# A change to a kernel

A Trainium2 kernel in raw Bass. Each change is traced through the code before it is run; then its result is given, and at the end why.

## The inputs

From the reference program:

~~~python
kernel_name = 'mk_adaln_d1_jaxref_r4_f0587b'
_drawn_inputs = setup_inputs
def setup_inputs(seed: int=0):
    np.random.seed(seed)
    _w = jnp.asarray
    def _L0_attn_setup():
        import jax, jax.numpy as jnp
        import numpy as np
        B, S, E, H, P = (2, 512, 256, 16, 512)
        HD = E // H
        key = jax.random.key(seed)
        ks = jax.random.split(key, 10)
        std = E ** (-0.5)
        x = jax.random.normal(ks[0], (B, S, E), jnp.float32)
        Wq = jax.random.normal(ks[1], (E, E), jnp.float32) * std
        Wk = jax.random.normal(ks[2], (E, E), jnp.float32) * std
        Wv = jax.random.normal(ks[3], (E, E), jnp.float32) * std
        Wo = jax.random.normal(ks[4], (E, E), jnp.float32) * std
        rel_key = jax.random.normal(ks[5], (P, HD), jnp.float32) * 0.02
        z = jnp.zeros((E,), jnp.float32)
        return {'x': x, 'Wq': Wq, 'bq': z, 'Wk': Wk, 'bk': z, 'Wv': Wv, 'bv': z, 'Wo': Wo, 'bo': z, 'rel_key': rel_key}
    _L0_attn_in = _L0_attn_setup()
    def _L0_ffn_setup():
        import jax, jax.numpy as jnp
        import numpy as np
        B, S, D, O, E, K = (2, 512, 256, 256, 8, 2)
        key = jax.random.key(seed)
        ks = jax.random.split(key, 6)
        def w(k, shape, fan_in):
            return jax.random.normal(k, shape, jnp.float32) * fan_in ** (-0.5)
        return {'x': jax.random.normal(ks[0], (B, S, D), jnp.float32), 'gate_w': w(ks[1], (E, D), D), 'gate_b': jnp.zeros((E,), jnp.float32), 'w1': w(ks[2], (E, D, O), D), 'b1': jnp.zeros((E, O), jnp.float32), 'w2': w(ks[3], (E, O, O), O), 'b2': jnp.zeros((E, O), jnp.float32), 'w3': w(ks[4], (E, O, O), O), 'b3': jnp.zeros((E, O), jnp.float32)}
    _L0_ffn_in = _L0_ffn_setup()
    _L0_c = _w((lambda *s: np.random.randn(*s).astype(np.float32) * 0.05)(4, 256))
    _L0_wmod = _w((lambda *s: np.random.randn(*s).astype(np.float32) * 0.05)(256, 6 * 256) * 256 ** (-0.5))
    _d = {'L0_attn_x': _L0_attn_in['x'], 'L0_attn_Wq': _L0_attn_in['Wq'], 'L0_attn_bq': _L0_attn_in['bq'], 'L0_attn_Wk': _L0_attn_in['Wk'], 'L0_attn_bk': _L0_attn_in['bk'], 'L0_attn_Wv': _L0_attn_in['Wv'], 'L0_attn_bv': _L0_attn_in['bv'], 'L0_attn_Wo': _L0_attn_in['Wo'], 'L0_attn_bo': _L0_attn_in['bo'], 'L0_attn_rel_key': _L0_attn_in['rel_key'], 'L0_ffn_gate_w': _L0_ffn_in['gate_w'], 'L0_ffn_gate_b': _L0_ffn_in['gate_b'], 'L0_ffn_w1': _L0_ffn_in['w1'], 'L0_ffn_b1': _L0_ffn_in['b1'], 'L0_ffn_w2': _L0_ffn_in['w2'], 'L0_ffn_b2': _L0_ffn_in['b2'], 'L0_ffn_w3': _L0_ffn_in['w3'], 'L0_ffn_b3': _L0_ffn_in['b3'], 'L0_c': _L0_c, 'L0_wmod': _L0_wmod}
    _x0 = _d['L0_attn_x']
    _d['L0_attn_x'] = jax.random.normal(jax.random.fold_in(jax.random.key(seed), 1), (4, 2048, 256), dtype=_x0.dtype)
    del _x0
    return _d
def setup_inputs(seed=0):
    import zlib
    import numpy as np
    out = dict(_drawn_inputs(seed))
    spreads = {'L0_attn_bq': (0.0, 2.0),
     'L0_attn_bk': (0.0, 2.0),
     'L0_attn_bv': (0.0, 0.305),
     'L0_attn_bo': (0.0, 0.323),
     'L0_ffn_gate_b': (0.0, 0.611),
     'L0_ffn_b1': (0.0, 2.0),
     'L0_ffn_b2': (0.0, 2.0),
     'L0_ffn_b3': (0.0, 0.8)}
    factors = {'L0_attn_rel_key': 53.731, 'L0_ffn_w1': 2.689}
    for name, (base, spread) in spreads.items():
        noise = np.random.default_rng([zlib.crc32(name.encode()), seed]).standard_normal(out[name].shape)
        drawn = base * np.exp(spread * noise) if base else spread * noise
        out[name] = jnp.asarray(drawn.astype(out[name].dtype))
    for name, factor in factors.items():
        out[name] = (out[name] * factor).astype(out[name].dtype)
    return out
~~~

## The kernel

This version passes the check below. Parts that the changes do not touch are left out, as marked.

~~~python
from contextlib import ExitStack
import concourse.bass as bass
from concourse import mybir
ALU = mybir.AluOpType
ACT = mybir.ActivationFunctionType
AX = mybir.AxisListType
F32 = mybir.dt.float32
F16 = mybir.dt.float16
U32 = mybir.dt.uint32
B, S, E = 4, 2048, 256
H, D, W = 16, 16, 512
P = 128
NB = S // P
EH = E // P
HH = 8
CH = 512
CPB = S // CH
NX = 8
EPS = 1e-5
TL = 2 * P
HALVES = 2
# ... lines 22 to 24 left out
G = 4
NJ = W // P + 1
MASK = 30000.0
LOWEST = -60000.0
REL0 = P + W - 1
# ... lines 30 to 35 stand in the diff
    def __enter__(self):
# ... lines 37 to 41 left out
    def sb(self, name, shape, dt=F32):
        return self.ctx.enter_context(self.nc.sbuf_tensor(f"{self.tag}_{name}", shape, dt))
    def ps(self, name, shape):
        return self.ctx.enter_context(self.nc.psum_tensor(f"{self.tag}_{name}", shape, F32))
    def sem(self, name):
        self.taken.append(self.nc.alloc_semaphore(name=f"{self.tag}_{name}"))
        return self.taken[-1]
    def sems(self, name, n):
        return [self.sem(f"{name}{i}") for i in range(n)]
# ... lines 51 to 64 stand in the diff
        self.bq, self.bk, self.r0 = (a.sb(n, [P, EH]) for n in ("bq", "bk", "r0"))
        self.bv = a.sb("bv", [P, E])
        self.x = a.sb("x", [P, 2, CH // P, E])
        self.weights, self.biases, self.x_first = a.sem("weights"), a.sem("biases"), a.sems("x_first", 2)
def load_keys(sp, io, dst, n, done):
    for u in range(2):
# ... lines 71 to 76 stand in the diff
                 io["s_v"][b * NB + j].rearrange("p h d -> p (h d)")).then_inc(att.kv_in[j], 16)
# ... lines 78 to 84 stand in the diff
    for part in range(2):
        for u in range(2):
# ... lines 87 to 100 stand in the diff
        e_c = a.sb("e_c", [P, EH, B])
        den = a.sb("den", [P, EH, B])
        rec = a.sb("rec", [P, EH, B])
# ... lines 104 to 112 stand in the diff
        rell = a.sb("rell", [D, RELW], F16)
        after = a.sb("after", [G, TABW], F16)
# ... lines 115 to 118 left out
        pool_step, act_exp, dve_step = a.sem("pool_step"), a.sem("act_exp"), a.sem("dve_step")
# ... lines 120 to 122 left out
        with nc.Block() as block:
# ... lines 124 to 152 left out
            def _(pool):
                n = [1]
                def link(ins):
                    n[0] += 1
                    ins.then_inc(pool_step, 1)
                    pool.wait_ge(pool_step, n[0])
                pool.memset(keep["ident"][:, :], 0.0)
# ... lines 160 to 165 stand in the diff
                                   fill=1.0, base=0, pattern=[[-1, P]], channel_multiplier=1)
                link(pool.affine_select(out=keep["ident"][:, :], in_=keep["ident"][:, :], compare_op=ALU.not_equal,
# ... lines 168 to 173 stand in the diff
                                            pattern=[[-D, G]], channel_multiplier=1))
                    link(pool.affine_select(out=rows, in_=rows, compare_op=ALU.is_ge, fill=0.0, base=D - 1,
                                            pattern=[[D, G]], channel_multiplier=-1))
                for n in range(1, NX):
                    last = pool.memset(keep["iota8"][:, n:n + 1], float(n))
                last.then_inc(pool_step, 1)
                pool.memset(att.which[:, :, :], MASK).then_inc(att.made, 1)
                pool.wait_ge(att.made, 1)
                pool.affine_select(out=att.which[:, :, :], in_=att.which[:, :, :], compare_op=ALU.is_equal,
# ... lines 183 to 189 stand in the diff
                act.activation(e_c[:, :, :], cT[:, :, :], ACT.Exp, scale=-1.0).then_inc(act_exp, 1)
            @block.vector
            def _(dve):
                n = [0]
                def link(ins):
                    n[0] += 1
                    ins.then_inc(dve_step, 1)
                    dve.wait_ge(dve_step, n[0])
# ... lines 198 to 220 left out
                link(dve.scalar_tensor_tensor(out=keep["gates"][:, :, :, :].rearrange("p k b e -> p (k b e)"),
                                              in0=sgn[:, :, :, :].rearrange("p k b e -> p (k b e)"), scalar=-1.0,
                                              in1=flat(raw),
                                              op0=ALU.add, op1=ALU.mult))
                for b in range(B):
                    dve.wait_ge(rows_ready, b + 1)
                    dve.tensor_copy(keep["rows_b"][:, 0, b, :], pg[b][:, 0, :])
                    dve.tensor_scalar(keep["rows_b"][:, 1, b, :], pg[b][:, 1, :], 1.0, None, ALU.add)
# ... lines 229 to 256 left out
def phase_project(nc, io, keep, memory, prj, att):
    with memory as a:
        JT = CH // P
# ... lines 260 to 265 left out
        xn = a.sb("xn", [P, 2, JT, E])
# ... lines 267 to 275 stand in the diff
        weights, biases, x_first, x_in = prj.weights, prj.biases, prj.x_first, a.sems("x_in", 2)
        xn_done, tp_done, hT_done = (a.sems(n, 2) for n in ("xn_done", "tp_done", "hT_done"))
# ... lines 278 to 284 stand in the diff
            a.sems(n, 4) for n in ("qp_done", "qf_done", "hi_done", "lo_done", "hi_out", "lo_out"))
        vp_done, vx_done, vx_out = (a.sems(n, 2) for n in ("vp_done", "vx_done", "vx_out"))
        xv = io["x"].rearrange("b (c j p) e -> (b c) p j e", j=JT, p=P)
        NK = B * CPB
# ... lines 289 to 295 stand in the diff
                def load_x(it):
# ... lines 297 to 310 left out
                for it in range(NK):
                    if it + 3 < NK:
                        load_x(it + 3)
                    if it + 1 < NK:
                        low_input(it + 1)
# ... lines 316 to 327 stand in the diff
                def norm(it):
# ... lines 329 to 414 left out
            def _(pe):
# ... lines 416 to 448 left out
                for it in range(NK):
                    if it + 1 < NK:
                        turn(it + 1)
# ... lines 452 to 458 stand in the diff
                            rows = slice(part * D, (part + 1) * D)
                            sp.wait_ge(done[n], it + 1)
                            sp.dma_start(io["s_q" if n < 2 else "s_k"][it * JT:(it + 1) * JT, n % 2, rows].rearrange("j d h t -> (d h) j t"),
                                         buf[:, n, :].rearrange("p (j t) -> p j t", t=P)).then_inc(out[n], 16)
                    for n in range(2):
                        sp.wait_ge(vx_done[n], it + 1)
# ... lines 465 to 471 stand in the diff
                        for n in range(2):
# ... lines 473 to 478 stand in the diff
                for n in range(4):
                    sp.wait_ge(hi_out[n], NK * 16)
# ... lines 481 to 492 stand in the diff
    RING = 2 * JT
    near = lambda i, j: i - j < NJ
# ... lines 495 to 504 left out
        for at, j in enumerate(js):
# ... lines 506 to 510 left out
    def token_steps(n, first):
# ... lines 512 to 519 left out
        if 0 <= n - 4 < NBLK and (n - 4) % JT == JT - 1:
# ... lines 521 to 528 stand in the diff
        maxima = max_steps(n + AHEAD) if n + AHEAD < NBLK else []
        places = [place_time(n % NB, j, part) for j in range(n % NB + 1) for part in range(3)] if 0 <= n < NBLK else [1.0]
# ... lines 531 to 541 left out
        for share, kind, at, s in sorted(line, key=lambda s: s[:3]):
# ... lines 543 to 554 left out
    last_max = {}
# ... lines 556 to 562 left out
        score, weigh, bank, step = (f or skip for f in (score, weigh, bank, step))
# ... lines 564 to 585 left out
    order(score=lambda n, j, k, t: take(("scores", t, k)),
# ... lines 587 to 593 stand in the diff
        mrow = a.sb("mrow", [H, 2, P], F16)
        on = a.sb("on", [P, 4, P])
        wog, gbo = a.sb("wog", [P, 2, EH, E]), a.sb("gbo", [P, 2, E])
        gw, gbias = a.sb("gw", [P, EH, NX]), a.sb("gbias", [P, NX])
        before, ones = a.sb("before", [P, P]), a.sb("ones", [P, P])
        x = a.sb("x", [P, 4, E])
        rs, at, aT = a.sb("rs", [P, H]), a.sb("at", [P, E]), a.sb("aT", [P, EH, P])
# ... lines 601 to 606 left out
        both, so_far = a.sb("both", [P, JT, NX]), a.sb("so_far", [P, JT + 1, NX])
        top, topf = a.sb("top", [P, JT, 8]), a.sb("topf", [P, JT, 8])
        topi = a.sb("topi", [P, JT, 8], U32)
        sums, rsum = a.sb("sums", [P, JT]), a.sb("rsum", [P, JT])
# ... lines 611 to 618 stand in the diff
        step_full, step_done, on_done = a.sem("step_full"), a.sem("step_done"), a.sem("on_done")
        x_in, x1_done, x1_out, xb_done = a.sems("x_in", 4), a.sem("x1_done"), a.sems("x1_out", 4), a.sem("xb_done")
        wo_in, wog_done, token_step, var_done, root_step, ln_done, h_step = (
            a.sem(n) for n in ("wo_in", "wog_done", "token_step", "var_done", "root_step", "ln_done", "h_step"))
        sh_done, ex_done, both_done, row_done = (
            a.sem(n) for n in ("sh_done", "ex_done", "both_done", "row_done"))
        h_out = a.sems("h_out", 2)
        NW = 3 * 16
        def pair_over(eng, k):
            eng.wait_ge(pair_done[k % 2], k // 2 + 1)
# ... lines 629 to 638 stand in the diff
                    if n >= 4:
# ... lines 640 to 650 left out
                def step(n):
                    if n == -AHEAD:
# ... lines 653 to 656 left out
                        sp.dma_start(gbias[:, :], io["gate_b"].partition_broadcast(P)).then_inc(weights, 16)
                        for eh in range(EH):
# ... lines 659 to 664 stand in the diff
                    if n + SLOTS - 1 < NBLK:
# ... lines 666 to 673 left out
                    if 0 <= n - 2 < NBLK:
                        store_x1(n - 2)
# ... lines 676 to 684 stand in the diff
                            load_kv(b + 1, j)
                order(step=step)
                for s in range(4):
                    sp.wait_ge(x1_out[s], NBLK // 4 * 16)
            @block.gpsimd
# ... lines 690 to 698 stand in the diff
                    pool.tensor_tensor(wog[:, b % 2], wog[:, b % 2], gate.unsqueeze(1).broadcast_to([P, EH, E]), ALU.mult)
                    pool.tensor_tensor(gbo[:, b % 2, :], gbo[:, b % 2, :], gate, ALU.mult).then_inc(wog_done, 1)
# ... lines 701 to 724 left out
                    pool.tensor_tensor(row, row, keep["rows_b"][:, 1, b, :], ALU.mult).then_inc(h_step, 1)
                    pool.wait_ge(h_step, n * 3 + 2)
                    pool.tensor_tensor(row, row, keep["rows_b"][:, 0, b, :], ALU.add).then_inc(h_step, 1)
# ... lines 728 to 749 left out
                def step(n):
# ... lines 751 to 763 stand in the diff
                                pair_over(pool, last_pair(n - 1))
                            expand(n + SLOTS - 1)
# ... lines 766 to 774 left out
            def _(dve):
# ... lines 776 to 781 left out
                def link(ins):
                    links[0] += 1
                    ins.then_inc(token_step, 1)
# ... lines 785 to 799 stand in the diff
                def bank(number, behind, kind, n, j=0, r=0):
                    if kind in ("near", "far"):
                        return maxima(number, behind, kind, n, j, r)
# ... lines 803 to 809 stand in the diff
                        dve.tensor_copy(mrow[:, n % 2, :], full[0:H, 0:P]).then_inc(step_done, 1)
                    if kind == "norm":
                        heads = full[:, :].rearrange("p (h r) -> p h r", r=2 * D)
# ... lines 813 to 860 left out
                        dve.tensor_copy(keep["row"][:, blocks, :], keep["rowf"][:, blocks, :]).then_inc(row_done, 1)
# ... lines 862 to 865 left out
                def weigh(n, j, k):
# ... lines 867 to 869 left out
                    if n:
                        dve.wait_ge(step_full, number_of[("norm", n - 1)] + 1)
                    dve.tensor_copy(on[:, :, :], po[:, :, :]).then_inc(on_done, 1)
                order(bank=bank, weigh=weigh)
            @block.scalar
# ... lines 875 to 881 stand in the diff
                        act.activation(pt[:, k % 2, :, t * 64:t * 64 + 64].rearrange("p h (x c) -> p x h c", x=2),
                                       full[:, :, :].rearrange("p x (h c) -> p x h c", c=XQ), ACT.Exp, scale=SCALE).then_inc(p_done[t], 1)
                    else:
                        act.activation(pt[:, k % 2].rearrange("p (e h) c -> p e h c", e=2)[:, :, 4 * t:4 * t + 4],
                                       full[:, :, :].rearrange("p e (h c) -> p e h c", c=P), ACT.Exp, scale=SCALE).then_inc(p_done[t], 1)
# ... lines 887 to 891 left out
# ... lines 892 to 897 stand in the diff
                        if what == "scores":
                            pe.wait_ge(p_done[which[0]], which[1] + 1)
# ... lines 900 to 951 stand in the diff
                    full = pk
                    if number:
                        pe.wait_ge(step_done, number)
# ... lines 955 to 980 left out
                    if kind == "logit":
                        pe.wait_ge(weights, NW)
                        pe.wait_ge(step_done, number_of[("turn_h", n * JT + JT - 1)] + 1)
                        for t in range(JT):
                            for k in range(EH):
                                last = pe.matmul(full[:, t * NX:(t + 1) * NX], hT[:, k, t, :], gw[:, k, :], start=(k == 0), stop=(k == EH - 1),
                                                 skip_group_check=True)
                    if kind == "count":
                        pe.wait_ge(both_done, n + 1)
                        for half, what in ((0, before), (1, ones)):
                            last = pe.matmul(full[:, half * JT * NX:(half + 1) * JT * NX], what[:, :], both[:, :, :].rearrange("p j n -> p (j n)"),
                                             start=True, stop=True, skip_group_check=True)
                    last.then_inc(step_full, 1)
# ... lines 994 to 1009 stand in the diff
                        pe.wait_ge(on_done, n)
# ... lines 1011 to 1017 stand in the diff
def phase_moe(nc, io, keep):
    JT = CH // P
    NC, NBLK, ROWS = B * CPB, B * NB, B * S // HALVES
    NH = 2 * ROWS // TL + NX - 1
    NT, HB = HALVES * NH, NBLK // HALVES
# ... lines 1023 to 1025 left out
    NW, SLOTS = 4, 8
    FETCH, LAG = NH + 4, 2
    with PhaseMemory(nc, "moe") as a:
# ... lines 1029 to 1032 left out
        back = a.sb("back", [P, NBLK, 2], U32)
        part, total = a.sb("part", [P, HB, 2]), a.sb("total", [P, HB, 2])
# ... lines 1035 to 1037 left out
        number, begun = a.sb("number", [1, NH, NX + 1]), a.sb("begun", [1, NH, NX + 1])
# ... lines 1039 to 1046 left out
        bank = [a.ps(f"bank{i}", [P, CH]) for i in range(8)]
        halves = lambda t: t[:, :].rearrange("p (j e) -> p j e", e=E)
        x = a.sb("x", [P, NBLK, E])
        space = w_f.rearrange("p n i k e -> p (n i k e)")
        got = space[:, 0:SLOTS * 2 * E].rearrange("p (s k e) -> p s k e", s=SLOTS, k=2)
        h = space[:, SLOTS * 2 * E:(SLOTS + 2) * 2 * E].rearrange("p (s e) -> p s e", e=E)
        weights, made = a.sem("weights"), a.sem("made")
# ... lines 1054 to 1063 left out
        with nc.Block() as block:
# ... lines 1065 to 1213 left out
                    dve.tensor_tensor(h[:, n % 4, :], h[:, n % 4, :], keep["gates"][:, 1, n // NB, :], ALU.mult).then_inc(gated, 1)
# ... lines 1215 to 1316 left out
            def _(pe):
# ... lines 1318 to 1336 left out
                for t in range(NT + 2):
# ... lines 1338 to 1356 left out
                    if 0 <= k < NT:
# ... lines 1358 to 1366 left out
                        last.then_inc(p3_full, 1)
# ... lines 1368 to 1376 stand in the diff
    "s_y0": ([2 * B * S // HALVES + (NX - 1) * TL, E], F32),
# ... lines 1378 to 1384 stand in the diff
    "row": ([P, B * NB, 2], U32), "rowf": ([P, B * NB, 2], F32), "probs": ([P, B * NB, 2], F32), "taken": ([P, HALVES, NX], F32),
# ... lines 1386 to 1388 left out
        io[name] = nc.dram_tensor(name, shape, dt).ap()
    with ExitStack() as ctx:
        keep = {name: ctx.enter_context(nc.sbuf_tensor(name, shape, dt)) for name, (shape, dt) in KEEP.items()}
        att, prj = PhaseMemory(nc, "att"), PhaseMemory(nc, "prj")
# ... lines 1393 to 1406 left out
    get = {name: _np.asarray(v) for name, v in inputs.items()}
# ... lines 1408 to 1418 left out
    arrays, io = {}, {}
# ... lines 1420 to 1422 left out
        io[name] = nc.dram_tensor(f"in_{name}", v.shape, _mybir.dt.from_np(v.dtype), kind="ExternalInput").ap()
# ... lines 1424 to 1427 left out
~~~

## The check

Each version is built for the chip and then run in the instruction-level simulator with its race detector on. The run must end, and the outputs must be finite and agree with the reference within bounds. A version can fail by a data race, a semaphore race, a deadlock, NaN or inf, wrong values, a read of memory that it has not written, or a refusal by the build. The simulator fills memory that was never written with NaN and refuses most reads of bytes that still belong to an earlier tile.

## Change 1, to the kernel above

~~~diff
--- before.py
+++ after.py
@@ -30,6 +30,11 @@
 RELW = REL0 + P + G - 2
 TABW = RELW - G + 1
 SLOTS, NG = 4, P // G
+HQ, VN = P // 2, D + 1
+WITHIN, ACROSS = range(5), range(5, 7)
+AHEAD = 2
+RINGK = NB + AHEAD
+QUADS, KQ_IN = 4, 8 * 16
 class PhaseMemory:
     def __init__(self, nc, tag):
         self.nc, self.tag, self.ctx, self.taken = nc, tag, ExitStack(), []
@@ -51,14 +56,19 @@
 class ForAttention:
     def __init__(self, a):
         self.kn = a.sb("kn", [P, NB, HH, P], F16)
-        self.vn = a.sb("vn", [P, NB, H, 2 * D])
+        self.vn = a.sb("vn", [P, NB, H, VN])
+        self.kq = a.sb("kq", [P, RINGK, QUADS, P], F16)
         self.qs = a.sb("qs", [P, SLOTS, 2, HH, P], F16)
         self.qe = a.sb("qe", [P, 2, H, P], F16)
         self.qz = a.sb("qz", [P, SLOTS, NG, H, G], F16)
         self.qx = a.sb("qx", [P, SLOTS, NG, H, G], F16)
+        self.qy = a.sb("qy", [P, 2, HQ // G, H, G], F16)
+        self.qq = a.sb("qq", [P, 2, QUADS, H // QUADS, HQ], F16)
         self.which = a.sb("which", [G, H, G], F16)
         self.made, self.built, self.spread = a.sem("made"), a.sem("built"), a.sem("spread")
+        self.lower = a.sem("lower")
         self.kv_in, self.qs_in, self.qe_in = a.sems("kv_in", NB), a.sems("qs_in", SLOTS), a.sems("qe_in", 2)
+        self.kq_in = a.sems("kq_in", RINGK)
 class ForProjection:
     def __init__(self, a):
         self.wq, self.wk, self.wv = (a.sb(n, [P, EH, E]) for n in ("wq", "wk", "wv"))
@@ -71,6 +81,11 @@
         for r, rows in ((0, 2 * D), (2 * D, D)):
             sp.dma_start(dst[64 * u + r:64 * u + r + rows].rearrange("r h t -> r (h t)"),
                          io["s_k"][n, u, 0:rows].rearrange("r h t -> r (h t)")).then_inc(done, 16)
+def load_quads(sp, io, att, m):
+    for row in range(0, P, D):
+        u, v = row // (2 * D) % 2, row // D % 2
+        sp.dma_start(att.kq[row:row + D, m % RINGK].rearrange("d c t -> d (c t)"),
+                     io["s_k"][m, u, 0:D, QUADS * v:QUADS * (v + 1)].rearrange("d c t -> d (c t)")).then_inc(att.kq_in[m % RINGK], 16)
 def load_keys_values(sp, io, att, b, j):
     load_keys(sp, io, att.kn[:, j], b * NB + j, att.kv_in[j])
     sp.dma_start(att.vn[:, j].rearrange("p h d -> p (h d)"),
@@ -78,7 +93,7 @@
 def load_queries(sp, io, att, n):
     s = n % SLOTS
     for u in range(2):
-        for r, rows in ((D, 2 * D + 1), (0, D)):
+        for r, rows in ((D, 2 * D), (0, D)):
             sp.dma_start(att.qs[64 * u + r:64 * u + r + rows, s, u].rearrange("r h t -> r (h t)"),
                          io["s_q"][n, u, 0:rows].rearrange("r h t -> r (h t)")).then_inc(att.qs_in[s], 16)
 def load_groups(sp, io, att, n):
@@ -87,14 +102,29 @@
             sp.dma_start(att.qe[64 * part:64 * part + 64, n % 2, u * HH:(u + 1) * HH].rearrange("p h t -> p (h t)"),
                          io["s_q"][n, u, part * D:(part + 1) * D].rearrange("r h t -> r (h t)")
                          .partition_broadcast(G)).then_inc(att.qe_in[n % 2], 16)
-def expand_groups(pool, keep, att, n, quarter):
-    s, u = n % SLOTS, quarter % 2
-    rows, dst = (G * D, att.qx) if quarter < 2 else (P, att.qz)
-    heads = slice(u * HH, (u + 1) * HH)
-    return pool.tensor_tensor(dst[0:rows, s, :, heads, :],
-                              att.qe[0:rows, n % 2, heads].rearrange("p h (g i) -> p g h i", i=G),
-                              keep["mask_i"][0:rows, :].unsqueeze(1).unsqueeze(1).broadcast_to([rows, NG, HH, G]),
-                              ALU.mult)
+def expand_across(pool, keep, att, n):
+    pool.wait_ge(att.lower, n + 1)
+    for part in ACROSS:
+        last = expand_groups(pool, keep, att, n, part)
+    last.then_inc(att.spread, 1)
+    pool.wait_ge(att.spread, n + 1)
+def expand_groups(pool, keep, att, n, part):
+    s, u = n % SLOTS, part % 2
+    if part < 4:
+        rows, dst = (G * D, att.qx) if part < 2 else (P, att.qz)
+        heads = slice(u * HH, (u + 1) * HH)
+        return pool.tensor_tensor(dst[0:rows, s, :, heads, :],
+                                  att.qe[0:rows, n % 2, heads].rearrange("p h (g i) -> p g h i", i=G),
+                                  keep["mask_i"][0:rows, :].unsqueeze(1).unsqueeze(1).broadcast_to([rows, NG, HH, G]),
+                                  ALU.mult)
+    mask = keep["mask_i"][0:64, :].unsqueeze(1)
+    if part == 5:
+        return pool.tensor_tensor(att.qy[64:128, n % 2], att.qe[0:64, n % 2, :, HQ:P].rearrange("p h (g i) -> p g h i", i=G),
+                                  mask.unsqueeze(1).broadcast_to([64, HQ // G, H, G]), ALU.mult)
+    half = part // 6
+    return pool.tensor_tensor(att.qq[64 * half:64 * half + 64, n % 2],
+                              att.qe[0:64, n % 2, :, half * HQ:(half + 1) * HQ].rearrange("p (a c) q -> p c a q", c=QUADS),
+                              mask.unsqueeze(3).broadcast_to([64, QUADS, H // QUADS, HQ]), ALU.mult)
 def phase_modulation(nc, io, keep, prj, att):
     with PhaseMemory(nc, "mod") as a:
         cT = a.sb("cT", [P, EH, B])
@@ -104,9 +134,8 @@
         silu = a.sb("silu", [P, EH, B])
         silu_b = a.sb("silu_b", [P, EH, B, P])
         wmod = a.sb("wmod", [P, EH, 6 * E])
-        mag = a.sb("mag", [P, 2, B, E])
         raw = a.sb("raw", [P, 2, B, E])
-        sgn = a.sb("sgn", [P, 2, B, E])
+        mag, sgn = keep["gates"], keep["rows_b"]
         relT = a.sb("relT", [D, W])
         relx = a.sb("relx", [D, RELW])
         relh = a.sb("relh", [D, RELW], F16)
@@ -160,6 +189,7 @@
                 pool.memset(keep["ident_h"][:, :], 0.0)
                 pool.memset(after[:, :], -MASK)
                 pool.memset(keep["mask_i"][:, :], 1.0)
+                pool.memset(keep["bound"][:, :], -LOWEST)
                 pool.memset(keep["iota8"][:, :], 0.0).then_inc(pool_step, 1)
                 pool.wait_ge(pool_step, 1)
                 pool.affine_select(out=keep["ident_h"][:, :], in_=keep["ident_h"][:, :], compare_op=ALU.not_equal,
@@ -168,6 +198,8 @@
                                         fill=1.0, base=0, pattern=[[-1, P]], channel_multiplier=1))
                 link(pool.affine_select(out=after[:, :], in_=after[:, :], compare_op=ALU.is_ge,
                                         fill=0.0, base=G - 2 - REL0, pattern=[[1, TABW]], channel_multiplier=-1))
+                link(pool.affine_select(out=keep["bound"][:, :], in_=keep["bound"][:, :], compare_op=ALU.is_ge,
+                                        fill=LOWEST, base=0, pattern=[[1, P]], channel_multiplier=-1))
                 for half in range(2):
                     rows = keep["mask_i"][64 * half:64 * half + 64, :]
                     link(pool.affine_select(out=rows, in_=rows, compare_op=ALU.is_ge, fill=0.0, base=0,
@@ -183,7 +215,7 @@
                                    fill=0.0, base=0, pattern=[[0, H], [-1, G]], channel_multiplier=1).then_inc(att.made, 1)
                 pool.memset(att.qs[:, :, :, :, :], 0.0)
                 pool.memset(att.kn[:, :, :, :], -1.0)
-                pool.wait_ge(pool_step, 8)
+                pool.wait_ge(pool_step, 9)
             @block.scalar
             def _(act):
                 act.wait_ge(loaded, 32)
@@ -267,9 +299,8 @@
         hf, hs = a.sb("hf", [P, 2, EH, CH]), a.sb("hs", [P, 2, 2, EH, CH], F16)
         ws = a.sb("ws", [P, 3, 2, EH, E], F16)
         qf = a.sb("qf", [P, 4, CH])
-        hi = a.sb("hi", [P, 4, CH], F16)
-        lo = a.sb("lo", [P, 4, CH], F16)
-        vx, nought = att.vn[:, NB - JT:NB], att.qs[:, SLOTS - 1, 0].rearrange("p h t -> p (h t)")
+        hi, lo = (att.kq[:, m:m + 4].rearrange("p n c t -> p n (c t)") for m in (4, 8))
+        vx = att.vn[:, NB - JT:NB]
         tp = [a.ps(f"tp{i}", [P, CH]) for i in range(EH)]
         qp = [a.ps(f"qp{i}", [P, CH]) for i in range(4)]
         vp = [a.ps(f"vp{i}", [P, 2, E]) for i in range(2)]
@@ -278,7 +309,6 @@
         ln_step, once = a.sem("ln_step"), a.sem("once")
         w_hi, w_split = a.sem("w_hi"), a.sem("w_split")
         h_hi, h_lo = a.sems("h_hi", 2), a.sems("h_lo", 2)
-        nought_out = a.sem("nought_out")
         var_done, sd_done = a.sems("var_done", 2), a.sems("sd_done", 2)
         LN = 6
         qp_done, qf_done, hi_done, lo_done, hi_out, lo_out = (
@@ -289,7 +319,7 @@
         EARLY = {5: [(load_groups, 0), (load_groups, 1)], 6: [(load_queries, 0)], 7: [(load_keys_values, 0)],
                  8: [(load_queries, 1)], 9: [(load_keys_values, 1)], 10: [(load_queries, 2)], 11: [(load_keys_values, 2)],
                  12: [(load_queries, 3)], 13: [(load_keys_values, 3)]}
-        EXPAND = {it: divmod(it - 7, 4) for it in range(7, 15)}
+        EXPAND = {7: (0, WITHIN[0:2]), 8: (0, WITHIN[2:4]), 9: (0, WITHIN[4:]), 10: (1, WITHIN[0:2]), 11: (1, WITHIN[2:4]), 12: (1, WITHIN[4:])}
         with nc.Block() as block:
             @block.gpsimd
             def _(pool):
@@ -316,12 +346,14 @@
                     for n in range(4):
                         low(it, n)
                     if it in EXPAND:
-                        n, quarter = EXPAND[it]
-                        if quarter == 0:
+                        n, parts = EXPAND[it]
+                        if parts[0] == 0:
                             pool.wait_ge(att.qe_in[n], 64)
-                        part = expand_groups(pool, keep, att, n, quarter)
-                        if quarter == 3:
-                            part.then_inc(att.spread, 1)
+                        for part in parts:
+                            last = expand_groups(pool, keep, att, n, part)
+                        if part == WITHIN[-1]:
+                            last.then_inc(att.lower, 1)
+                            expand_across(pool, keep, att, n)
             @block.vector
             def _(dve):
                 dve.memset(vx[:, :, :, D:], 1.0)
@@ -452,7 +484,6 @@
                     products(it)
             @block.sync
             def _(sp):
-                sp.dma_start(io["s_q"][:, :, 2 * D].rearrange("b u h t -> (b u) (h t)"), nought[:, :]).then_inc(nought_out, 16)
                 for it in range(NK):
                     for n in range(4):
                         for part, (buf, done, out) in enumerate(((hi, hi_done, hi_out), (lo, lo_done, lo_out))):
@@ -465,7 +496,6 @@
                         sp.dma_start(io["s_v"][(it * 2 + n) * 2:(it * 2 + n) * 2 + 2].rearrange("i p h d -> p i (h d)"),
                                      vx[:, 2 * n:2 * n + 2, :, :].rearrange("p i h d -> p i (h d)")).then_inc(vx_out[n], 16)
                     if it == min(EARLY):
-                        sp.wait_ge(nought_out, 16)
                         for n in range(4):
                             sp.wait_ge(hi_out[n], 16 * (it - 1))
                             sp.wait_ge(lo_out[n], 16 * (it - 1))
@@ -473,6 +503,7 @@
                             sp.wait_ge(vx_out[n], 16 * (it - 1))
                     for load, n in EARLY.get(it, []):
                         if load is load_keys_values:
+                            load_quads(sp, io, att, n)
                             load(sp, io, att, 0, n)
                         else:
                             load(sp, io, att, n)
@@ -481,12 +512,12 @@
                     sp.wait_ge(lo_out[n], NK * 16)
                 for n in range(2):
                     sp.wait_ge(vx_out[n], NK * 16)
-                sp.wait_ge(nought_out, 16)
                 for n in range(4):
                     sp.wait_ge(att.kv_in[n], 80)
+                    sp.wait_ge(att.kq_in[n], KQ_IN)
                     sp.wait_ge(att.qs_in[n], 64)
 def phase_attention(nc, io, keep, memory, first):
-    AHEAD, NPAIR, JT = 2, 3, 4
+    NPAIR, JT = 3, 4
     KM = 3 * D
     XQ = P // 4
     NBLK = B * NB
@@ -521,8 +552,8 @@
             out += [(0.6, ("count", (n - 4) // JT))]
         return out
     TAIL = 4
-    place_time = lambda i, j, part: 1.0 if part == 2 else 1.5 if near(i, j) else 0.45
-    step_time = {"near": 0.94, "far": 0.44, "turn": 0.44, "rows": 0.12, "norm": 0.44, "back": 0.22, "out": 0.43,
+    place_time = lambda i, j, part: 1.1 if part == 2 else 1.45 if near(i, j) else 0.3
+    step_time = {"near": 0.6, "far": 0.3, "turn": 0.44, "rows": 0.12, "norm": 0.44, "back": 0.22, "out": 0.43,
                  "turn_h": 0.22, "logit": 0.9, "count": 0.3}
     plan, counted, turning = {}, {"max": 0, "step": 0}, []
     for n in range(-AHEAD, NBLK + TAIL):
@@ -587,7 +618,8 @@
           bank=lambda number, behind, kind, *_: take(("maxima", number)) if kind in ("near", "far") else None)
     with memory as a:
         kn, vn, qs, qe, qz, qx = first.kn, first.vn, first.qs, first.qe, first.qz, first.qx
-        kx = a.sb("kx", [P, AHEAD, HH, P], F16)
+        kq, qy, qq = first.kq, first.qy, first.qq
+        nought = a.sb("nought", [P, CH], F16)
         pt = a.sb("pt", [P, 2, H, P])
         acc = a.sb("acc", [P, 2, H, P], F16)
         mx = a.sb("mx", [P, 2, H])
@@ -611,8 +643,8 @@
         pairs = [a.ps(f"pair{n}", [P, 2, CH]) for n in range(NPAIR)]
         po = a.ps("po", [P, 4, P])
         pk = a.ps("pk", [P, CH])
-        kv_in, qs_in, qe_in, spread = first.kv_in, first.qs_in, first.qe_in, first.spread
-        made, cleared, weights, kx_in = a.sem("filled"), a.sem("cleared"), a.sem("weights"), a.sem("kx_in")
+        kv_in, kq_in, qs_in, qe_in, spread = first.kv_in, first.kq_in, first.qs_in, first.qe_in, first.spread
+        made, weights = a.sem("filled"), a.sem("weights")
         m_out, m_in = a.sem("m_out"), a.sems("m_in", 2)
         s_full, p_done, pair_done = a.sems("s_full", 2), a.sems("p_done", 2), a.sems("pair_done", 2)
         max_full, max_done = a.sem("max_full"), a.sem("max_done")
@@ -629,10 +661,13 @@
         with nc.Block() as block:
             @block.sync
             def _(sp):
-                load_k = lambda dst, n, done: load_keys(sp, io, dst, n, done)
                 load_kv = lambda b, j: load_keys_values(sp, io, first, b, j)
                 load_qs = lambda n: load_queries(sp, io, first, n)
                 load_qe = lambda n: load_groups(sp, io, first, n)
+                def load_kq(m):
+                    if m >= RINGK:
+                        sp.wait_ge(max_done, last_max[(m - RINGK) // NB * NB + NB - 1] + 1)
+                    load_quads(sp, io, first, m)
                 xv = io["x"].rearrange("b (n p) e -> (b n) p e", p=P)
                 x1v = io["s_x"].rearrange("(n p) e -> n p e", p=P)
                 def load_x(n):
@@ -659,6 +694,7 @@
                             sp.dma_start(gw[:, eh, :], io["gwT"][eh * P:(eh + 1) * P, :]).then_inc(weights, 16)
                         sp.wait_ge(m_in[1], 32)
                         for j in range(4, NB):
+                            load_kq(j)
                             load_kv(0, j)
                     if n < 0:
                         return
@@ -676,9 +712,11 @@
                     b, i = divmod(n, NB)
                     if i == NB // 2 and n + NB < NBLK:
                         load_wo(b + 1)
-                        sp.wait_ge(cleared, 1)
                         for j in range(AHEAD):
-                            load_k(kx[:, j], (b + 1) * NB + j, kx_in)
+                            load_kq((b + 1) * NB + j)
+                    if i == NB - AHEAD and n + NB < NBLK:
+                        for j in range(AHEAD, NB):
+                            load_kq((b + 1) * NB + j)
                     if i == NB - 1 and n + 1 < NBLK:
                         for j in range(NB):
                             pair_over(sp, pairs_before(n) + j)
@@ -690,9 +728,11 @@
             def _(pool):
                 def expand(n):
                     pool.wait_ge(qe_in[n % 2], n // 2 * 64 + 64)
-                    for quarter in range(4):
-                        last = expand_groups(pool, keep, first, n, quarter)
-                    last.then_inc(spread, 1)
+                    pool.wait_ge(max_done, last_max[n - 2] + 1)
+                    for part in WITHIN:
+                        last = expand_groups(pool, keep, first, n, part)
+                    last.then_inc(first.lower, 1)
+                    expand_across(pool, keep, first, n)
                 def batch_weights(b):
                     pool.wait_ge(wo_in, (b + 1) * 32)
                     gate = keep["gates"][:, 0, b, :]
@@ -751,13 +791,13 @@
                     if n == -AHEAD:
                         pool.memset(before[:, :], 1.0).then_inc(made, 1)
                         pool.memset(ones[:, :], 1.0)
+                        pool.memset(nought[:, :], 0.0)
                         pool.memset(halfway[:, :], -0.5)
                         pool.wait_ge(made, 1)
                         pool.affine_select(out=before[:, :], in_=before[:, :], compare_op=ALU.is_ge, fill=0.0, base=-1,
                                            pattern=[[1, P]], channel_multiplier=-1).then_inc(made, 1)
                         pool.wait_ge(made, 2)
                         expand(2)
-                        pool.memset(kx[:, :, :, :], -1.0).then_inc(cleared, 1)
                     if 0 <= n < NBLK:
                         if n + SLOTS - 1 < NBLK:
                             if n:
@@ -785,15 +825,19 @@
                     dve.wait_ge(token_step, links[0])
                 def maxima(number, behind, kind, n, j, t):
                     full = pairs[pair_of["maxima", number]]
-                    dve.wait_ge(max_full, number + 1)
+                    dve.wait_ge(max_full, 2 * (number + 1))
                     if kind == "near":
-                        held = acc[:, n % 2, :, 2 * t * XQ:(2 * t + 2) * XQ].rearrange("p h (x c) -> p x h c", c=XQ)
-                        got = full[:, :, :].rearrange("p x (h c) -> p x h c", c=XQ)
+                        held = acc[:, n % 2].rearrange("p h (e t c) -> p t e h c", e=2, t=2)[:, t]
+                        got = full[:, :, :].rearrange("p e (h c) -> p e h c", c=XQ)
                     else:
-                        held = acc[:, n % 2].rearrange("p (e h) c -> p h e c", e=2)[:, 4 * t:4 * t + 4]
-                        got = full[:, :, :].rearrange("p x (h e c) -> p (x h) e c", e=2, c=P)
+                        held = acc[:, n % 2, t * HH:(t + 1) * HH].rearrange("p h (e c) -> p e h c", e=2)
+                        got = full[:, :, :].rearrange("p e (h c) -> p e h c", c=HQ)
                     if behind is None:
-                        dve.tensor_scalar(held, got, LOWEST, None, ALU.max).then_inc(max_done, 1)
+                        bound = keep["bound"][:, :].rearrange("p (e t c) -> p t e c", e=2, t=2)[:, t]
+                        for e in range(2):
+                            last = dve.scalar_tensor_tensor(out=held[:, e], in0=got[:, e], scalar=LOWEST,
+                                                            in1=bound[:, e].unsqueeze(1).broadcast_to([P, H, XQ]), op0=ALU.max, op1=ALU.min)
+                        last.then_inc(max_done, 1)
                     else:
                         dve.wait_ge(max_done, behind + 1)
                         dve.tensor_tensor(held, got, held, ALU.max).then_inc(max_done, 1)
@@ -803,7 +847,7 @@
                     full = pk
                     dve.wait_ge(step_full, number + 1)
                     if kind == "turn":
-                        dve.reduce_max(mx[:, n % 2, 4 * r:4 * r + 4], full[:, :].rearrange("p (h k) -> p h k", k=P), AX.X).then_inc(step_done, 1)
+                        dve.reduce_max(mx[:, n % 2, :].rearrange("p (a c) -> p c a", c=QUADS)[:, r], full[:, :].rearrange("p (h k) -> p h k", k=P), AX.X).then_inc(step_done, 1)
                     if kind == "rows":
                         if n >= 2:
                             dve.wait_ge(m_in[n % 2], n // 2 * 32)
@@ -875,7 +919,7 @@
             def _(act):
                 def score(n, j, k, t):
                     full = pairs[pair_of["scores", t, k]]
-                    act.wait_ge(s_full[t], k + 1)
+                    act.wait_ge(s_full[t], 2 * (k + 1))
                     if k >= 2:
                         pair_over(act, k - 2)
                     if near(n % NB, j):
@@ -892,6 +936,7 @@
             @block.tensor
             def _(pe):
                 pe.wait_ge(made, 2)
+                pe.matmul(po[:, :, :].rearrange("p c t -> p (c t)"), nought[:, 0:P], nought[:, :], start=True, stop=True)
                 def pair_free(unit):
                     if held_by[unit]:
                         what, *which = held_by[unit]
@@ -900,52 +945,57 @@
                         else:
                             pe.wait_ge(max_done, which[0] + 1)
                     return pairs[pair_of[unit]]
-                def near_scores(bank, keys, n, j, x, exact):
+                def near_scores(bank, n, j, x):
                     s, rows = n % SLOTS, 64 + KM + 1
-                    pairs, groups = bank.rearrange("p (e h c) -> p e h c", e=2, h=HH), bank.rearrange("p (h g i) -> p h g i", h=H, i=G)
+                    halves, groups = bank.rearrange("p (e h c) -> p e h c", e=2, h=HH), bank.rearrange("p (h g i) -> p h g i", h=H, i=G)
                     for h in range(HH):
-                        pe.matmul(pairs[:, :, h], keys[0:rows, h, :], qs[0:rows, s, :, h, x * XQ:(x + 1) * XQ],
+                        pe.matmul(halves[:, :, h], kn[0:rows, j, h, :], qs[0:rows, s, :, h, x * XQ:(x + 1) * XQ],
                                   start=(h == 0), stop=False, skip_group_check=True)
                     for g in range(XQ // G):
                         y = REL0 + 1 - G - (n % NB - j) * P - (x * XQ + G * g)
-                        last = pe.matmul(groups[:, :, g], keep["table_x"][:, y:y + P], qx[0:G * D + G, s, x * (XQ // G) + g],
-                                         start=False, stop=(g == XQ // G - 1 and not exact), skip_group_check=True)
-                        if exact:
-                            last = pe.matmul(groups[:, :, g], keep["table_z"][:, y:y + P], qz[:, s, x * (XQ // G) + g],
-                                             start=False, stop=(g == XQ // G - 1), skip_group_check=True)
+                        pe.matmul(groups[:, :, g], keep["table_x"][:, y:y + P], qx[0:G * D + G, s, x * (XQ // G) + g],
+                                  start=False, stop=False, skip_group_check=True)
+                        last = pe.matmul(groups[:, :, g], keep["table_z"][:, y:y + P], qz[:, s, x * (XQ // G) + g],
+                                         start=False, stop=(g == XQ // G - 1), skip_group_check=True)
                     return last
-                def far_maxima(bank, n, j, r):
-                    s, rows = n % SLOTS, 64 + KM + 1
-                    for h in range(2):
-                        last = pe.matmul(bank[:, 2 * h * P:(2 * h + 2) * P].rearrange("p (e c) -> p e c", c=P), kn[0:rows, j, 2 * r + h, :],
-                                         qs[0:rows, s, :, 2 * r + h, :], start=True, stop=True, skip_group_check=True)
+                def near_maxima(banks, n, j, t):
+                    keys, last = kq[:, (n // NB * NB + j) % RINGK], [None, None]
+                    groups = banks.rearrange("p e (c a g i) -> p e g a c i", c=QUADS, a=H // QUADS, i=G)
+                    for c in range(QUADS):
+                        for e in range(2):
+                            rows = slice(64 * e, 64 * e + 64)
+                            pe.matmul(banks[:, e, c * P:(c + 1) * P], keys[rows, c, :], qq[rows, n % 2, c, :, t * XQ:(t + 1) * XQ],
+                                      start=(c == 0), stop=False, skip_group_check=True)
+                    for g in range(XQ // G):
+                        for e in range(2):
+                            y = REL0 + 1 - G - (n % NB - j) * P - (e * HQ + t * XQ + G * g)
+                            table, moving = ((keep["table_x"][0:64], qx[0:64, n % SLOTS]), (keep["table_z"][64:128], qy[64:128, n % 2]))[e]
+                            last[e] = pe.matmul(groups[:, e, g], table[:, y:y + P], moving[:, t * (XQ // G) + g],
+                                                start=False, stop=(g == XQ // G - 1), skip_group_check=True)
+                    return last
+                def far_maxima(banks, n, j, t):
+                    keys, last = kq[:, (n // NB * NB + j) % RINGK], [None, None]
+                    for c in range(2):
+                        for e in range(2):
+                            rows = slice(64 * e, 64 * e + 64)
+                            last[e] = pe.matmul(banks[:, e, 2 * c * P:(2 * c + 2) * P], keys[rows, 2 * t + c, :], qq[rows, n % 2, 2 * t + c],
+                                                start=True, stop=True, skip_group_check=True)
                     return last
                 def far_scores(banks, n, j, t):
-                    s = n % SLOTS
+                    s, last = n % SLOTS, [None, None]
                     for h in range(HH // 2):
                         for e in range(2):
                             rows, head = slice(64 * e, 64 * e + KM + 1), HH // 2 * t + h
-                            last = pe.matmul(banks[:, e, h * P:(h + 1) * P], kn[rows, j, head, :], qs[rows, s, e, head, :],
-                                             start=True, stop=True, skip_group_check=True)
+                            last[e] = pe.matmul(banks[:, e, h * P:(h + 1) * P], kn[rows, j, head, :], qs[rows, s, e, head, :],
+                                                start=True, stop=True, skip_group_check=True)
                     return last
                 def maxima(number, kind, n, j, t):
-                    b, i = divmod(n, NB)
                     full = pair_free(("maxima", number))
-                    if kind == "near":
-                        early = b > 0 and i < AHEAD
-                        if j == i and t == 0:
-                            pe.wait_ge(qs_in[n % SLOTS], n // SLOTS * 64 + 64)
-                            pe.wait_ge(spread, n + 1)
-                        if early and t == 0 and j == i:
-                            pe.wait_ge(kx_in, b * AHEAD * 64)
-                        elif not early and t == 0 and (j == i or i == AHEAD):
-                            pe.wait_ge(kv_in[j], b * 80 + 80)
-                    for x in range(2):
-                        if kind == "near":
-                            last = near_scores(full[:, x], kx[:, j] if early else kn[:, j], n, j, 2 * t + x, False)
-                        else:
-                            last = far_maxima(full[:, x], n, j, 2 * t + x)
-                    last.then_inc(max_full, 1)
+                    if j == n % NB and t == 0:
+                        pe.wait_ge(spread, n + 1)
+                        pe.wait_ge(kq_in[n % RINGK], (n // RINGK + 1) * KQ_IN)
+                    for last in (near_maxima if kind == "near" else far_maxima)(full, n, j, t):
+                        last.then_inc(max_full, 1)
                 def bank(number, behind, kind, n, j=0, r=0):
                     if kind in ("near", "far"):
                         return maxima(number, kind, n, j, r)
@@ -994,16 +1044,17 @@
                 def score(n, j, k, t):
                     b, i = divmod(n, NB)
                     if j == t == 0:
+                        pe.wait_ge(qs_in[n % SLOTS], n // SLOTS * 64 + 64)
                         pe.wait_ge(m_in[n % 2], n // 2 * 32 + 32)
-                    if t == 0 and i < AHEAD and j == i:
+                    if t == 0 and j == i:
                         pe.wait_ge(kv_in[j], b * 80 + 80)
                     full = pair_free(("scores", t, k))
                     if near(i, j):
                         for x in range(2):
-                            last = near_scores(full[:, x], kn[:, j], n, j, 2 * t + x, True)
+                            near_scores(full[:, x], n, j, 2 * t + x).then_inc(s_full[t], 1)
                     else:
-                        last = far_scores(full, n, j, t)
-                    last.then_inc(s_full[t], 1)
+                        for last in far_scores(full, n, j, t):
+                            last.then_inc(s_full[t], 1)
                 def weigh(n, j, k):
                     i = n % NB
                     if j == 0 and n:
@@ -1011,7 +1062,7 @@
                     for t in range(2):
                         pe.wait_ge(p_done[t], k + 1)
                     for h in range(H):
-                        last = pe.matmul(po[32 * (h % 4):32 * (h % 4) + 32, h // 4, :], vn[:, j, h, :], pt[:, k % 2, h, :],
+                        last = pe.matmul(po[32 * (h % 4):32 * (h % 4) + VN, h // 4, :], vn[:, j, h, :], pt[:, k % 2, h, :],
                                          start=(j == 0 and h < 4), stop=(j == i and h >= H - 4), skip_group_check=True)
                     last.then_inc(pair_done[k % 2], 1)
                 order(score=score, weigh=weigh, bank=bank)
@@ -1368,9 +1419,9 @@
                         expert.pop(k)
 SCRATCH = {
     "s_rel": ([2, D, RELW], F16),
-    "s_q": ([B * NB, 2, 2 * D + 1, HH, P], F16),
+    "s_q": ([B * NB, 2, 2 * D, HH, P], F16),
     "s_k": ([B * NB, 2, 2 * D, HH, P], F16),
-    "s_v": ([B * NB, P, H, 2 * D], F32),
+    "s_v": ([B * NB, P, H, VN], F32),
     "s_m": ([B * NB, H, P], F16),
     "s_x": ([B * S, E], F32),
     "s_h": ([HALVES * PART + TL, E], F32),
@@ -1378,7 +1429,7 @@
     "s_y1": ([2 * B * S // HALVES + (NX - 1) * TL, E], F32),
 }
 KEEP = {
-    "ident": ([P, P], F32), "ident_h": ([P, P], F16), "iota8": ([P, NX], F32), "mask_i": ([P, G], F16),
+    "ident": ([P, P], F32), "ident_h": ([P, P], F16), "iota8": ([P, NX], F32), "mask_i": ([P, G], F16), "bound": ([P, P], F16),
     "table_x": ([G * D + G, TABW], F16), "table_z": ([P, TABW], F16),
     "shift_a": ([P, EH, B], F32), "scale_a": ([P, EH, B], F32),
     "rows_b": ([P, 2, B, E], F32), "gates": ([P, 2, B, E], F32),
~~~

### Trace

1. Hunks in order.
- Constants: HQ=64, VN=17, AHEAD=2, RINGK=18, QUADS=4, KQ_IN=128.
- ForAttention: `vn` narrows to 17; `kq`, `qy`, `qq`, `lower` and 18 `kq_in` are new.
- `load_quads`; `load_queries` loses row 2D.
- `expand_groups` has parts 0-6, with `expand_across` for 5 and 6.
- Modulation: `mag`, `sgn` alias `gates`, `rows_b`; `bound` is built; the pool_step total becomes 9.
- Projection: `hi`, `lo` alias `kq` 4-11; `nought` and its waits go; EXPAND is redrawn.
- Attention: `kx` goes, `nought` comes; maxima use row-half matmuls on `kq`/`qq`/`qy`; max_full and s_full count by two; `acc` heads are permuted; `weigh` writes 17 partitions.
- Scratch shapes and `bound` in KEEP.

2. Key layout. `u, v = row // (2 * D) % 2, row // D % 2`: rows 0,16,32,48 give (0,0),(0,1),(1,0),(1,1), and rows 64-112 repeat them. With a=2u+v, rows 16a..16a+15 hold heads 4a+c. Eight DMAs of 16 give 128 = KQ_IN. `qq` takes head (a c) to [c, a, q] and mask_i keeps a = p//16. Each 64-row product is one head's hi·hi term. These agree.

3. Part arithmetic. `half = part // 6` gives 0 for part 4 and 1 for part 6; part 5 returns earlier. Mask shapes broadcast to [64,16,16,4] and [64,4,4,64], equal to output and input. Parts 5 and 6 read partitions 0-63 and write 64-127. Could another Pool core meet unfinished bytes? Both inputs share a start partition, `pool.wait_ge(att.lower, n + 1)` precedes them and `pool.wait_ge(att.spread, n + 1)` follows them. The Trainium skill asks for a completion wait when a different core's partitions are read (GPSIMD reference), and the waits supply it. It does not say that an output at another start partition is refused.

4. Projection expansion. it 7,8,9 run n=0 parts (0,1),(2,3),(4), then 5,6; it 10,11,12 do n=1. lower and spread reach 1, then 2. `qe_in[n]` at 64 is 2 parts x 2 u x 16. Correct.

5. Aliases in the projection. `hi` is kq 4-7 and `lo` is 8-11; EARLY quads fill 0-3, disjoint. load_kq(4..15) comes in attention after `sp.wait_ge(hi_out[n], NK * 16)` and the same for lo_out. `vx` is vn slots 12-15, the early values go to 0-3. Early quads read s_k blocks 0-3, written at it=0, after hi_out >= 16*(5-1). Closed.

6. Modulation. Does aliasing lose data? `gates` is written from sgn (rows_b) and raw under `link`, which waits; only then does `keep["rows_b"][:, 0, b, :]` get written. mag's readers are in left-out lines; gates is no input of that last instruction. Pool count: 1 for iota8, ident 1, after 1, bound 1, mask 4, final memset 1, in all 9, matching the wait. `bound` is inserted after `after`, so low thresholds keep their meaning. The printed link calls thus agree with the old 8 as well.

7. SBUF in the projection, bytes per partition. att: kn 32768, vn 17408, kq 18432, qs 16384, qe 8192, qz 16384, qx 16384, qy 4096, qq 4096, which 128 = 134272. Printed keep: 22176. prj: 15384. Projection: xn 8192, hf 8192, hs 8192, ws 6144, qf 8192 = 38912. Sum 210744 of about 212992, leaving 2248 for left-out lines. Modulation: 171832 + 34468 = 206300. Attention: 134272 + 22176 + about 42500, roughly 198900, leaving about 14000 for lines 601-606. The printed lines fit; the projection total is tight and stays a residual risk.

8. Near maxima layout. Bank e holds (c a q32), so slot h'=4c+a and query e*64+t*32+q. `held` is "p h (e t c) -> p t e h c"[:, t], the same query. The table index y subtracts e*HQ+t*XQ+G*g; its smallest value is 636-512-124=0, in bounds. For e=1 qy group t*8+g is query 64+32t+4g, correct. table_z rows 64-127 meet the lo part of q in `qz`, so they should be the hi table; the lines that fill them are left out.

9. Far layout: quad 2t+c fills 256 columns (a, q64), slots 8t+4c+a, equal to `held` at t*HH. `mx` is viewed "(a c) -> c a"[:, r], so slot 4r+a lands at head 4a+r. The permutation is undone. Outputs [P,128] against moving [64,4,32], and [4,4,4] against [16,4], differ in shape but not in count or order; the Trainium skill does not say that shapes must match.

10. PSUM. Row half e writes only bank e of a pair, so two row tiles never write one bank together, the condition the Trainium skill sets on its PSUM page. start at c==0 clears the bank's bits; c=1..3 overwrite, and the table products add. Far starts at each c on disjoint columns, with no later accumulation. Correct.

11. Mask. Maxima no longer add the mask term. `bound` keeps 60000 where q-p>=0 and LOWEST elsewhere, both exact in fp16. The first update computes min(max(got,-60000),bound), for each e, on [P,16,32]. It must be the diagonal block: the js order is left out, but the old code put its qs_in and spread waits at j==i, which fits a diagonal start. Only one input is PSUM.

12. Counts. maxima increments max_full twice and DVE waits 2*(number+1); near and far scores each increment s_full twice and ACT waits 2*(k+1). Matmuls complete in order, so the pair proves both banks.

13. Ring. m=16,17 load at i=8 with no wait. At i=14, b=0, m=18 reuses slot 0 and waits last_max[15], whose maxima belong to step 13; block 18's maxima come at step 16. For m=32, key 14's last block is 15, also past. PE waits (n//18+1)*128: n=17 wants 128, n=18 wants 256 on slot 0. Last, n=63: slot 9, 4*128; loads 9,27,45,63 are four. No cycle.

14. Does `expand(2)` hang on last_max[0]? made=2 is raised before it; PE needs kq_in[0] and spread 1, both from the projection; DVE needs no Pool result there. At step n, expand(n+3) waits last_max[n+1], due in step n-1. qy/qq reuse is covered by that wait.

15. qs row 48. Formerly zeroed per load; now only scores read it, after m_in. Can m for n overwrite it while scores n-4 read? m follows maxima n, which PE issues at step n-2 after scores n-4 and completes in order. qs_in is now waited on at score j=t=0, and kv_in at each j==i, covering j<i within the batch. kx's waits left together with kx.

16. po partitions 17-31 of each quadrant: `on` copies all. The first matmul writes zeros everywhere from `nought`, whose memset precedes the made=2 instruction. Later start clears bits, not data. The `norm` column read is left out; column 16 still holds the sum.

17. No fault follows from the printed lines. Riskiest access is the whole-`po` copy after narrowing, closed by the zero matmul; then comes the kq ring, closed by the last_max wait. Residual doubt lies in SBUF space, builder shape rules and the diagonal-first order. The forecast is a pass.

Verdict before the run: it passes the check (chance of passing: 77 in 100).

### Result

The version passed the check. It also gave the right result on a Trainium2 chip.

## Why change 1 passed

A near version failed with a data race:

~~~text
RaceCondition: Serialization hazard (Pool instruction with Q7 core 4 writing SBUF partitions 64-79 then Pool instruction with Q7 core 0 writing SBUF partitions 64-79): the earlier instruction is Pool instruction #97 and engine Pool is only synchronized with Pool instructions through #89 when the current instruction issues; two Q7 cores both reading, or both writing, the same 16 SBUF partitions at the same time can corrupt data and hang the Pool engine (seen on trn2 hardware). Make the Pool engine wait for the earlier instruction's completion before it issues the current one.
Earlier instruction:
[cut]
~~~

From that version to this one:

~~~diff
--- before.py
+++ after.py
@@ -31,5 +31,6 @@
 TABW = RELW - G + 1
 SLOTS, NG = 4, P // G
-HQ, VN, EXPANSIONS = P // 2, D + 1, 7
+HQ, VN = P // 2, D + 1
+WITHIN, ACROSS = range(5), range(5, 7)
 AHEAD = 2
 RINGK = NB + AHEAD
@@ -66,4 +67,5 @@
         self.which = a.sb("which", [G, H, G], F16)
         self.made, self.built, self.spread = a.sem("made"), a.sem("built"), a.sem("spread")
+        self.lower = a.sem("lower")
         self.kv_in, self.qs_in, self.qe_in = a.sems("kv_in", NB), a.sems("qs_in", SLOTS), a.sems("qe_in", 2)
         self.kq_in = a.sems("kq_in", RINGK)
@@ -101,4 +103,10 @@
                          io["s_q"][n, u, part * D:(part + 1) * D].rearrange("r h t -> r (h t)")
                          .partition_broadcast(G)).then_inc(att.qe_in[n % 2], 16)
+def expand_across(pool, keep, att, n):
+    pool.wait_ge(att.lower, n + 1)
+    for part in ACROSS:
+        last = expand_groups(pool, keep, att, n, part)
+    last.then_inc(att.spread, 1)
+    pool.wait_ge(att.spread, n + 1)
 def expand_groups(pool, keep, att, n, part):
     s, u = n % SLOTS, part % 2
@@ -111,8 +119,8 @@
                                   ALU.mult)
     mask = keep["mask_i"][0:64, :].unsqueeze(1)
-    if part == 4:
+    if part == 5:
         return pool.tensor_tensor(att.qy[64:128, n % 2], att.qe[0:64, n % 2, :, HQ:P].rearrange("p h (g i) -> p g h i", i=G),
                                   mask.unsqueeze(1).broadcast_to([64, HQ // G, H, G]), ALU.mult)
-    half = part - 5
+    half = part // 6
     return pool.tensor_tensor(att.qq[64 * half:64 * half + 64, n % 2],
                               att.qe[0:64, n % 2, :, half * HQ:(half + 1) * HQ].rearrange("p (a c) q -> p c a q", c=QUADS),
@@ -312,5 +320,5 @@
                  8: [(load_queries, 1)], 9: [(load_keys_values, 1)], 10: [(load_queries, 2)], 11: [(load_keys_values, 2)],
                  12: [(load_queries, 3)], 13: [(load_keys_values, 3)]}
-        EXPAND = {it: [divmod(2 * (it - 7) + m, EXPANSIONS) for m in range(2)] for it in range(7, 14)}
+        EXPAND = {7: (0, WITHIN[0:2]), 8: (0, WITHIN[2:4]), 9: (0, WITHIN[4:]), 10: (1, WITHIN[0:2]), 11: (1, WITHIN[2:4]), 12: (1, WITHIN[4:])}
         with nc.Block() as block:
             @block.gpsimd
@@ -338,10 +346,13 @@
                     for n in range(4):
                         low(it, n)
-                    for n, part in EXPAND.get(it, []):
-                        if part == 0:
+                    if it in EXPAND:
+                        n, parts = EXPAND[it]
+                        if parts[0] == 0:
                             pool.wait_ge(att.qe_in[n], 64)
-                        last = expand_groups(pool, keep, att, n, part)
-                        if part == EXPANSIONS - 1:
-                            last.then_inc(att.spread, 1)
+                        for part in parts:
+                            last = expand_groups(pool, keep, att, n, part)
+                        if part == WITHIN[-1]:
+                            last.then_inc(att.lower, 1)
+                            expand_across(pool, keep, att, n)
             @block.vector
             def _(dve):
@@ -718,9 +729,9 @@
                 def expand(n):
                     pool.wait_ge(qe_in[n % 2], n // 2 * 64 + 64)
-                    for part in range(EXPANSIONS):
-                        if part == 4:
-                            pool.wait_ge(max_done, last_max[n - 2] + 1)
+                    pool.wait_ge(max_done, last_max[n - 2] + 1)
+                    for part in WITHIN:
                         last = expand_groups(pool, keep, first, n, part)
-                    last.then_inc(spread, 1)
+                    last.then_inc(first.lower, 1)
+                    expand_across(pool, keep, first, n)
                 def batch_weights(b):
                     pool.wait_ge(wo_in, (b + 1) * 32)
~~~

The easiest place to break is the Pool expansion whose operands start at different partitions. Parts 5 and 6 read `att.qe[0:64...]` and write `att.qy[64:128...]` or `att.qq[64:128...]`. Parts 0 to 4 have inputs and output starting at partition 0. Pool cores are counted from an operand's start, so the core writing partitions 64-79 is core 4 for an output at 0 and core 0 for an output at 64.

The near version's printed expansion lines issue all seven parts with no wait on earlier Pool work. Its message names this: core 4 writing 64-79, then core 0 writing 64-79, with Pool synchronized only through #89 when #97 was the earlier one. The message is cut before it shows the two instructions. The later one fits an output that starts at 64, the `qy` part or the second half of `qq`. The earlier one fits any output that starts at 0 and reaches past partition 64: a `qz` part does, and so may Pool work of the projection that runs between the parts, such as `low`, whose body is left out.

This version sorts the parts into `WITHIN` and `ACROSS`. `last.then_inc(att.lower, 1)` and `pool.wait_ge(att.lower, n + 1)` close the way in; `pool.wait_ge(att.spread, n + 1)` closes the way out. The deciding rule, two cores on the same 16 partitions, comes from the message. The GPSIMD page gives the related stale-read rule for different cores and asks for a wait on the producer's completion.

The trace in hindsight. The forecast was right. Step 3 decided it: it found the 0-63 to 64-127 crossing and both waits, but argued from unfinished bytes; the message's hazard is two cores writing the same 16 partitions, even of different buffers. The same waits cover both.

Step 13 says more than the print shows in "m=16,17 load at i=8 with no wait": `load_kq` adds no wait for m < 18, but `load_wo(b + 1)` stands before them with its body left out. Its remaining counts recompute: n=63 uses slot 9 and 4*128.

The pass settles the doubts on space, shapes of equal count, and an output at another start partition. Steps 6, 7, 8, 11 and 16 rested partly on left-out lines.

To carry over. When a change adds Pool instructions whose output starts at another partition than their neighbours' operands, map each operand's cores from its own start and check for a Pool completion wait both before and after the group.
